# Reworked tail of the last quad of row tiles, with the closing work shared across engines and the Pool loop's stores moved earlier

A Trainium2 kernel in raw Bass, reviewed for correctness before it was run.

## The reference

~~~python
import numpy as np
import jax
import jax.numpy as jnp
def _softmax(x, axis=-1):
    return jax.nn.softmax(x, axis=axis)
def _gelu(x):
    return jax.nn.gelu(x, approximate=True)
def _silu(x):
    return jax.nn.silu(x)
def _sigmoid(x):
    return jax.nn.sigmoid(x)
def _layernorm(x, axis=-1, eps=1e-05):
    m = jnp.mean(x, axis=axis, keepdims=True)
    v = jnp.var(x, axis=axis, keepdims=True)
    return (x - m) / jnp.sqrt(v + eps)
def _scatter_add(tgt, idx, src, axis=0):
    return tgt.at[idx].add(src)
def _segment_sum(src, seg, n):
    return jax.ops.segment_sum(src, seg, n)
kernel_name = 'mk_adj_resnorm_d1_adj_r2_b0c785'
def setup_inputs(seed: int=0):
    np.random.seed(seed)
    _w = jnp.asarray
    def _rec_inputs():
        import jax
        import jax.numpy as jnp
        _gk = jax.random.key(seed)
        x = -0.0005207 + 1.001 * jax.random.normal(jax.random.fold_in(_gk, 1), (4096, 128), jnp.float32)
        _a = jax.random.bernoulli(jax.random.fold_in(_gk, 2), 0.00390625, (4096, 4096))
        _a = jnp.logical_or(_a, jnp.swapaxes(_a, -1, -2))
        _a = jnp.logical_or(_a, jnp.eye(4096, dtype=bool))
        adj = _a.astype(jnp.int32)
        return (x, adj)
    x, adj = _rec_inputs()
    def _L0_gnn_setup():
        import jax, jax.numpy as jnp
        import numpy as np
        N = 4096
        IN_CH = 128
        HID = 128
        NEG_INF = -1000000000.0
        key = jax.random.key(seed)
        ks = jax.random.split(key, 7)
        inlayer = jax.random.normal(ks[0], (N, IN_CH), dtype=jnp.float32)
        adj_mat = jax.random.randint(ks[1], (N, N), 0, 2, dtype=jnp.int32)
        s0 = (6.0 / (IN_CH + HID)) ** 0.5
        s1 = (6.0 / (HID + 1)) ** 0.5
        W = jax.random.uniform(ks[2], (HID, IN_CH), jnp.float32, -s0, s0)
        w1 = jax.random.uniform(ks[3], (1, HID), jnp.float32, -s1, s1)
        b1 = jax.random.uniform(ks[4], (1,), jnp.float32, -s1, s1)
        w2 = jax.random.uniform(ks[5], (1, HID), jnp.float32, -s1, s1)
        b2 = jax.random.uniform(ks[6], (1,), jnp.float32, -s1, s1)
        return {'inlayer': inlayer, 'adj_mat': adj_mat, 'W': W, 'w1': w1, 'b1': b1, 'w2': w2, 'b2': b2}
    _L0_gnn_all = _L0_gnn_setup()
    _L0_gnn_in = {k: v for k, v in _L0_gnn_all.items() if k in ('W', 'w1', 'b1', 'w2', 'b2')}
    del _L0_gnn_all
    return {'x': x, 'adj': adj, 'L0_gnn_W': _L0_gnn_in['W'], 'L0_gnn_w1': _L0_gnn_in['w1'], 'L0_gnn_b1': _L0_gnn_in['b1'], 'L0_gnn_w2': _L0_gnn_in['w2'], 'L0_gnn_b2': _L0_gnn_in['b2']}
def reference(x, adj, L0_gnn_W, L0_gnn_w1, L0_gnn_b1, L0_gnn_w2, L0_gnn_b2):
    import jax
    import jax.numpy as jnp
    def _L0_gnn_ref(inlayer, adj_mat, W, w1, b1, w2, b2):
        import jax, jax.numpy as jnp
        import numpy as np
        N = 4096
        IN_CH = 128
        HID = 128
        NEG_INF = -1000000000.0
        in_fts = W @ inlayer.T
        f1 = (w1 @ in_fts).T + b1
        f2 = (w2 @ in_fts).T + b2
        logits = f1 + f2.T
        bias_mat = jnp.where(adj_mat > 0, 0.0, NEG_INF).astype(logits.dtype)
        coefs = jax.nn.softmax(jax.nn.leaky_relu(logits) + bias_mat, axis=-1)
        vals = coefs @ inlayer
        return vals
    x = _layernorm(x + _L0_gnn_ref(x, adj, L0_gnn_W, L0_gnn_w1, L0_gnn_b1, L0_gnn_w2, L0_gnn_b2), axis=-1)
    return x
_drawn_inputs = setup_inputs
def setup_inputs(seed=0):
    import zlib
    import numpy as np
    out = dict(_drawn_inputs(seed))
    spreads = {}
    factors = {}
    for name, (base, spread) in spreads.items():
        noise = np.random.default_rng([zlib.crc32(name.encode()), seed]).standard_normal(out[name].shape)
        drawn = base * np.exp(spread * noise) if base else spread * noise
        out[name] = jnp.asarray(drawn.astype(out[name].dtype))
    for name, factor in factors.items():
        out[name] = (out[name] * factor).astype(out[name].dtype)
    return out
~~~

## The kernel before

This version passed the check below.

Parts that the change does not touch are left out, as marked.

~~~python
from contextlib import ExitStack
import concourse.bass as bass
from concourse import mybir
ALU = mybir.AluOpType
ACT = mybir.ActivationFunctionType
F32 = mybir.dt.float32
F16 = mybir.dt.float16
BF16 = mybir.dt.bfloat16
FP8 = mybir.dt.float8e5
I32 = mybir.dt.int32
U32 = mybir.dt.uint32
I8 = mybir.dt.int8
AX_X = mybir.AxisListType.X
P = 128
SQ = 32
NEG_SLOPE = 0.01
NEG_INF = 1.0e9
EPS = 1.0e-5
SCALE = 64.0
LOW = 2048.0
TINY = 2.0 ** -60
F2_SPAN = 13.8
F_ABS = 31.0
X_MAX = 510.0
X_MIN = 0.25
EDGE = -68.0
MINUS = 0x3C3C3C3C
PLUS = 0x80808080
def gat_kernel(nc, x, adj, W, w1, b1, w2, b2, out):
    N, D = x.shape
    NT = N // P
    QT = 4
    NQ = NT // QT
    A = P // SQ
    JA = N // A
    NK = JA // SQ
    KB = 4
    NB = NK // KB
    G = P // SQ
    DV = D + 1
    BCH = 4
    CN = NK // BCH
    NXB = NK // KB
    TB = G * JA
# ... lines 45 to 49 left out
    with ExitStack() as ctx:
        def sb(name, shape, dt):
            return ctx.enter_context(nc.sbuf_tensor(name, shape, dt))
        def sem(name):
            return ctx.enter_context(nc.semaphore(name))
# ... lines 55 to 101 left out
        gsum = sb("gsum", [P, NT], F32)
        mrow = sb("mrow", [P, NT], F32)
        ea = sb("ea", [P, 2, NT], F32)
        ac = sb("ac", [P, 2, NT], F32)
        xt8 = sb("xt8", [P, NB], F32)
        xt1 = sb("xt1", [P, 1], F32)
        xeps = sb("xeps", [P, DV], F32)
        ntot = sb("ntot", [P, QT, DV], F32)
        rec = sb("rec", [P, QT], F32)
        bns = sb("bns", [P, 2, QT, 6], F32)
        mv = sb("mv", [P, 2, QT, 2], F32)
        vpe = sb("vpe", [P, QT], F32)
        mhalf = sb("mhalf", [P, QT], F32)
        rstd = sb("rstd", [P, 2, QT], F32)
        nmr = sb("nmr", [P, 2, QT], F32)
        own = sb("own", [P, 3, QT], F32)
        rec_l, vpe_l, rstd_l = (own[:, i] for i in range(3))
        gnmax = sb("gnmax", [P, 1], F32)
        gden = sb("gden", [P, 1], F32)
        ps = ctx.enter_context(nc.psum_tensor("ps", [P, 8, 512], F32))
        STAT_BANK = (3, 7)
        FIRST = 3
        w_in = sem("w_in")
        w12_in = sem("w12_in")
        b12_in = sem("b12_in")
        xl_in = [sem(f"xl_in{i}") for i in range(BCH)]
        xn_in = sem("xn_in")
        nat_in = [sem(f"nat_in{i}") for i in range(QT)]
        ident_zero = sem("ident_zero")
        same_step = sem("same_step")
        consts_ready = sem("consts_ready")
        pick_ready = sem("pick_ready")
# ... lines 134 to 163 left out
        rows_ready = sem("rows_ready")
        row_step = sem("row_step")
        ea_ready = sem("ea_ready")
        y_act = sem("y_act")
        y_ready = [sem(f"y_ready{m}") for m in range(2)]
        hi_ready = [sem(f"hi_ready{m}") for m in range(2)]
        table_ready = [sem(f"table_ready{m}") for m in range(2)]
        xt1_ready = sem("xt1_ready")
        xsum_made = sem("xsum_made")
        xeps_ready = sem("xeps_ready")
        sign_ready = sem("sign_ready")
        cast_done = sem("cast_done")
        comb_done = sem("comb_done")
        turn_done = sem("turn_done")
        plus_ready = sem("plus_ready")
        sums_made = sem("sums_made")
        sums_out = sem("sums_out")
        sums_added = sem("sums_added")
        low_lifted = sem("low_lifted")
        total_ready = sem("total_ready")
        rec_ready = sem("rec_ready")
        y_done = sem("y_done")
        bn_step = sem("bn_step")
        mv_ready = sem("mv_ready")
        pool_step = sem("pool_step")
        rstd_ready = sem("rstd_ready")
        out_ready = sem("out_ready")
        last_step = sem("last_step")
        last_var_ready = sem("last_var_ready")
        last_rstd_ready = sem("last_rstd_ready")
        last_ready = sem("last_ready")
        last_stored = sem("last_stored")
        out_stored = [sem(f"out_stored{i}") for i in range(2)]
        flag_ready = sem("flag_ready")
        g_adj_in = sem("g_adj_in")
        g_f2_made = sem("g_f2_made")
        g_f2_ready = sem("g_f2_ready")
        g_step = sem("g_step")
        g_max_ready = sem("g_max_ready")
        g_exp_ready = sem("g_exp_ready")
        g_turned = sem("g_turned")
        g_pt_ready = sem("g_pt_ready")
        g_sum_made = sem("g_sum_made")
        g_out_ready = sem("g_out_ready")
        g_rstd = sem("g_rstd")
        g_stored = sem("g_stored")
        steps_begun = {e.engine: sem(f"steps_begun_{n}") for n, e in
# ... lines 211 to 216 left out
        EARLY = 4
        AHEAD = 3
        block = ctx.enter_context(nc.Block())
        def fast(eng):
            eng.wait_ge(flag_ready, 1)
            return eng.value_load(flag[0:1, 0:1], min_val=0, max_val=1)
        def apart(eng):
            eng.sem_inc(steps_begun[eng.engine], 1)
        def load_x(eng, a, h):
            bs = slice(h * NB // BCH, (h + 1) * NB // BCH)
            eng.dma_start(xl[a * SQ:(a + 1) * SQ, :].rearrange("r (b n) -> r b n", b=NB)[:, bs],
                          x_cols[a][:, bs]).then_inc(xl_in[h], 16)
        def load_part(eng, t, c, a):
            dst = nat[a * SQ:(a + 1) * SQ, c, :].rearrange("s (g c) -> s g c", g=G)
            eng.dma_start(dst, adj_v[t, a]).then_inc(nat_in[c], 16)
        @block.sync
        def _(sp):
            def load_near(t, c):
                for a in range(A // 2):
                    load_part(sp, t, c, a)
            def load_tile(q, c):
                sp.wait_ge(cast_done, QT * q + c - QT + 1)
                apart(sp)
                load_near(QT * q + c, c)
            sp.dma_start(wsb[0:P // 2, :], W[0:P // 2, :]).then_inc(w_in, 16)
            for a in range(A // 2):
                load_x(sp, a, 0)
            for h in range(1, BCH):
                for a in range(A // 2):
                    load_x(sp, a, h)
            for t in range(QT):
                load_near(t, t)
            for c in range(AHEAD):
                load_tile(1, c)
            go = fast(sp)
            with sp.If(go):
                def load_quad(q, first=0):
                    for c in range(first, QT):
                        load_tile(q, c)
                load_quad(1, first=AHEAD)
                load_quad(2)
                load_quad(3)
                with sp.Fori(2, NQ // 2) as turn:
                    load_quad(2 * turn)
                    load_quad(2 * turn + 1)
                sp.wait_ge(out_ready, NQ - 1)
                for g in range(G):
                    sp.dma_start(out_g[NQ - 2, g], ybt[g * SQ:(g + 1) * SQ, 0]).then_inc(last_stored, 16)
                for c in range(QT):
                    sp.wait_ge(last_ready, c + 1)
                    for g in range(G):
                        sp.dma_start(out_g[NQ - 1, g][:, c],
                                     post[g * SQ:(g + 1) * SQ, 1, 0, c, 0:D]).then_inc(last_stored, 16)
                sp.wait_ge(out_stored[0], 16 * G * (NQ // 2 - 1))
                sp.wait_ge(out_stored[1], 16 * G * (NQ // 2 - 1))
                sp.wait_ge(last_stored, 16 * G * (QT + 1))
            with sp.Else():
                for c in range(QT):
                    sp.wait_ge(nat_in[c], 16 * A * (2 if c < AHEAD else 1))
                sp.wait_ge(cast_done, EARLY)
                with sp.Fori(0, NQ) as q:
                    for c in range(QT):
                        for g in range(G):
                            sp.dma_start(nat[g * SQ:(g + 1) * SQ, 0, :], adj_g[QT * q + c, g]).then_inc(g_adj_in, 16)
                        sp.wait_ge(g_out_ready, QT * q + c + 1)
                        apart(sp)
                        for g in range(G):
                            sp.dma_start(out_g[q, g][:, c],
                                         ybt[g * SQ:(g + 1) * SQ, 1, 0, :]).then_inc(g_stored, 16)
                        sp.wait_ge(g_stored, 16 * G * (QT * q + c + 1))
                        apart(sp)
            sp.nop()
        @block.gpsimd
        def _(pool):
# ... lines 291 to 303 left out
            pool.affine_select(out=same[:, :], in_=same[:, :], compare_op=ALU.is_ge, fill=0.0, base=0,
                               pattern=[[-SQ, A], [0, SQ]], channel_multiplier=1).then_inc(same_step, 1)
            pool.wait_ge(same_step, 2)
            pool.affine_select(out=same[:, :], in_=same[:, :], compare_op=ALU.is_ge, fill=0.0, base=SQ - 1,
                               pattern=[[SQ, A], [0, SQ]], channel_multiplier=-1).then_inc(consts_ready, 1)
            pool.wait_ge(f1_made, 2)
            pool.wait_ge(cast_done, 3)
            for g in range(G):
                pool.dma_start(xn[g * SQ:(g + 1) * SQ, :, :], x_g[g]).then_inc(xn_in, 16)
            pool.wait_ge(f1n_ready, G)
            pool.wait_ge(gst_ready, 2)
            pool.tensor_scalar(gsum[:, :], f1n[:, :], gst[:, 0:1], None, ALU.add).then_inc(row_step, 1)
            pool.tensor_scalar(ea[:, 1, :], f1n[:, :], NEG_SLOPE, None, ALU.mult).then_inc(row_step, 1)
            pool.wait_ge(row_step, 2)
            pool.tensor_scalar(mrow[:, :], gsum[:, :], 0.0, NEG_SLOPE, ALU.min, ALU.mult).then_inc(row_step, 1)
            pool.tensor_scalar(ea[:, 0, :], gsum[:, :], 0.0, None, ALU.max).then_inc(row_step, 1)
            pool.wait_ge(row_step, 4)
            pool.tensor_tensor(mrow[:, :], mrow[:, :], ea[:, 0, :], ALU.add).then_inc(row_step, 1)
            pool.wait_ge(row_step, 5)
            pool.tensor_tensor(ea[:, 0, :], gsum[:, :], mrow[:, :], ALU.subtract)
            pool.tensor_tensor(ea[:, 1, :], ea[:, 1, :], mrow[:, :], ALU.subtract).then_inc(ea_ready, 1)
            pool.tensor_tensor(rng[:, 0:1], gst[:, 0:1], gst[:, 1:2], ALU.add).then_inc(rng_step, 1)
            pool.tensor_scalar(rng[:, 1:2], gst[:, 0:1], gst[:, 1:2], None, ALU.max).then_inc(rng_step, 1)
            pool.wait_ge(rng_step, 2)
            pool.tensor_tensor(rng[:, 1:2], rng[:, 1:2], gst[:, 2:3], ALU.add).then_inc(rng_step, 1)
            pool.tensor_scalar(rng[:, 0:1], rng[:, 0:1], F2_SPAN, None, ALU.is_le).then_inc(rng_step, 1)
            pool.tensor_scalar(rng[:, 2:3], gst[:, 3:4], X_MAX ** 2, None, ALU.is_le).then_inc(rng_step, 1)
            pool.tensor_scalar(rng[:, 3:4], gst[:, 3:4], X_MIN ** 2 * NK * D, None, ALU.is_ge).then_inc(rng_step, 1)
            pool.wait_ge(rng_step, 6)
            pool.tensor_scalar(rng[:, 1:2], rng[:, 1:2], F_ABS, None, ALU.is_le).then_inc(rng_step, 1)
            pool.tensor_tensor(rng[:, 2:3], rng[:, 2:3], rng[:, 3:4], ALU.mult).then_inc(rng_step, 1)
            pool.wait_ge(rng_step, 8)
            pool.tensor_tensor(rng[:, 0:1], rng[:, 0:1], rng[:, 1:2], ALU.mult).then_inc(rng_step, 1)
            pool.wait_ge(rng_step, 9)
            pool.tensor_scalar(flag[:, :], rng[:, 0:1], rng[:, 2:3], None, ALU.mult).then_inc(flag_ready, 1)
            go = fast(pool)
            with pool.If(go):
                def rows(q, s):
                    pool.wait_ge(mv_ready, q + 1)
                    apart(pool)
                    pool.tensor_scalar(nmr[:, s], mv[:, s, :, 0], -1.0, None, ALU.mult)
                    pool.tensor_scalar(vpe[:, :], mv[:, s, :, 1], EPS, None, ALU.add).then_inc(pool_step, 1)
                    pool.wait_ge(pool_step, 2 * q + 1)
                    pool.tensor_tensor(rstd[:, s], vpe[:, :], mhalf[:, :], ALU.pow).then_inc(pool_step, 1)
                    pool.wait_ge(pool_step, 2 * q + 2)
                    pool.tensor_tensor(nmr[:, s], nmr[:, s], rstd[:, s], ALU.mult).then_inc(rstd_ready, 1)
                def store(q, s):
                    pool.wait_ge(out_ready, q + 1)
                    apart(pool)
                    for g in range(G):
                        pool.dma_start(out_g[q, g], ybt[g * SQ:(g + 1) * SQ, s]).then_inc(out_stored[s], 16)
                rows(0, 0)
                with pool.Fori(1, NQ // 2) as turn:
                    rows(2 * turn - 1, 1)
                    store(2 * turn - 2, 0)
                    rows(2 * turn, 0)
                    store(2 * turn - 1, 1)
                for c in range(QT):
                    pool.wait_ge(last_var_ready, c + 1)
                    pool.tensor_tensor(rstd_l[:, c:c + 1], vpe_l[:, c:c + 1], mhalf[:, 0:1],
                                       ALU.pow).then_inc(last_rstd_ready, 1)
            with pool.Else():
                with pool.Fori(0, NT) as t:
                    pool.wait_ge(mv_ready, t + 1)
                    apart(pool)
                    pool.tensor_scalar(vpe[:, 0:1], mv[:, 0, 0, 1:2], EPS, None, ALU.add).then_inc(pool_step, 1)
                    pool.wait_ge(pool_step, t + 1)
                    pool.tensor_tensor(rstd[:, 0, 0:1], vpe[:, 0:1], mhalf[:, 0:1], ALU.pow).then_inc(g_rstd, 1)
            pool.nop()
        @block.scalar
        def _(act):
            act.dma_start(wsb[P // 2:P, :], W[P // 2:P, :]).then_inc(w_in, 16)
            for h in range(BCH):
                for a in range(A // 2, A):
                    load_x(act, a, h)
            def load_far(t, c):
                for a in range(A // 2, A):
                    load_part(act, t, c, a)
            def signs(t, c, between=None):
                for g in range(G):
                    ins = act.activation(sgn[:, c, g * JA:(g + 1) * JA], f2b[:, :], ACT.Sign,
                                         bias=nf1l[:, bass.ds(G * t + g, 1)], scale=-1.0)
                    if g == 1 and between:
                        between()
                ins.then_inc(sign_ready, 1)
            def xT_out(b):
                act.wait_ge(x_turned, b + 1)
                act.activation(xT[:, b * 512:(b + 1) * 512], ps[:, 4 + b % 2, :], ACT.Copy,
                               accum_out=xt8[:, b:b + 1]).then_inc(xT_ready, 1)
            def f2_sums(n0, n1):
                act.wait_ge(xv_ready, 1)
                for n in range(n0, n1):
                    ins = act.activation(junk[:, n * D:(n + 1) * D], xv[:, n * D:(n + 1) * D], ACT.Copy, accum_out=f2raw[:, n:n + 1])
                ins.then_inc(f2raw_act, 1)
            def square(h):
                act.wait_ge(xl_in[h], 16 * A)
# ... lines 400 to 405 left out
            def scales(m, src):
                act.wait_ge(exp_ready, 2 - m)
                act.activation(cs[:, m, :], src[:, :], ACT.Copy, scale=SCALE * LOW).then_inc(cs_ready[m], 1)
                act.activation(btv[m][:, :, D], src[:, :], ACT.Copy, scale=SCALE).then_inc(den_hi[m], 1)
            def scale_act(h):
                act.wait_ge(cs_ready[0], 1)
                act.wait_ge(table_ready[1], h + 1)
                for i in range(CN):
                    ins = act.activation(ybuf[:, h, i], xl_chunk(h)[:, i], ACT.Copy,
                                         scale=cs[:, 0, h * CN + i:h * CN + i + 1])
                ins.then_inc(y_act, 1)
            def rows_out():
                act.wait_ge(nf1_made, 2)
# ... lines 419 to 480 left out
            act.wait_ge(ea_ready, 1)
            act.activation(ac[:, :, :], ea[:, :, :], ACT.Exp).then_inc(rows_ready, 1)
            act.wait_ge(rows_ready, 1)
            act.activation(ac[:, 0, :], ac[:, 0, :], ACT.Copy, scale=0.5).then_inc(rows_ready, 1)
            go = fast(act)
            with act.If(go):
                def ahead(q, c, n, loaded=False):
# ... lines 488 to 491 left out
                    signs(t, slot)
                def evacuate(q, s, c):
                    act.wait_ge(sums_made, QT * q + c + 1)
                    if c == 0 and not (isinstance(q, int) and q < 2):
                        act.wait_ge(total_ready, q - 1)
                    for m in range(2):
                        ins = act.activation(post[:, s, m, c, :], ps[:, 2 * c + m, 0:2 * DV], ACT.Copy,
                                             scale=ac[:, m, bass.ds(QT * q + c, 1)])
                    ins.then_inc(sums_out, 1)
                def normalise(q, s):
                    act.wait_ge(rstd_ready, q + 1)
                    for c in range(QT):
                        ins = act.activation(ybt[:, s, c, :], ybt[:, s, c, :], ACT.Identity,
                                             bias=nmr[:, s, c:c + 1], scale=rstd[:, s, c:c + 1])
                    ins.then_inc(out_ready, 1)
                LEAD = 6
                def quad(q, s, leads=(LEAD,) * QT):
# ... lines 509 to 515 left out
                ahead(0, 0, 4, True)
                evacuate(0, 0, 0)
                ahead(0, 1, 4, True)
                evacuate(0, 0, 1)
                ahead(0, 2, 4, True)
                evacuate(0, 0, 2)
                ahead(0, 3, 4)
                ahead(0, 3, 5)
                evacuate(0, 0, 3)
                ahead(0, 3, 6)
                quad(1, 1)
                with act.Fori(1, NQ // 2 - 1) as turn:
                    quad(2 * turn, 0)
                    quad(2 * turn + 1, 1)
                quad(NQ - 2, 0, (LEAD,) * 2)
                for c in range(QT):
                    evacuate(NQ - 1, 1, c)
                    if c == 2:
                        normalise(NQ - 2, 0)
            with act.Else():
                P_nat = sgn[:, :].rearrange("p t n -> p (t n)").bitcast(F32)
                with act.Fori(0, NT) as t:
                    act.wait_ge(g_max_ready, t + 1)
                    act.activation(P_nat, P_nat, ACT.Exp, bias=gnmax[:, 0:1],
                                   accum_out=gden[:, 0:1]).then_inc(g_exp_ready, 1)
            act.nop()
        @block.vector
        def _(dve):
            def xv_product(h):
                dve.wait_ge(xl_in[h], 16 * A)
                dve.tensor_tensor(xv_chunk(h), xl_chunk(h), v2_rows, ALU.mult).then_inc(xv_ready, 1)
            def f2_sum(h):
                dve.wait_ge(xv_ready, h + 1)
                dve.tensor_reduce(f2raw[:, h * CN:(h + 1) * CN], xv_chunk(h), AX_X, ALU.add).then_inc(f2raw_ready, 1)
            def f2_rows():
                dve.transpose(f2b.rearrange("p (b r k) -> p b k r", r=SQ, k=KB),
                              f2l.rearrange("p (b k o) -> p b k o", k=KB, o=1).to_broadcast([P, NB, KB, SQ])
                              ).then_inc(f2b_ready, 1)
            def spread_f1(part, n0, n1, bank, at):
                w = n1 - n0
                dve.wait_ge(f1_made, part + 1)
                dve.scalar_tensor_tensor(out=f1s[:, :, n0:n1],
                                         in0=ps[:, bank, None, at:at + w].to_broadcast([P, A, w]),
                                         scalar=b12[:, 0:1],
                                         in1=same.rearrange("p (a s) -> p a s", a=A)[:, :, 0:1].to_broadcast([P, A, w]),
                                         op0=ALU.add, op1=ALU.mult).then_inc(f1s_ready, 1)
            def stat_max(j, c0, c1):
                w = c1 - c0
# ... lines 564 to 567 left out
                dve.tensor_scalar(stdiag[0:w, c0:c1], ident[0:w, 0:w], stmax[0:w, j:j + 1], None,
                                  ALU.mult).then_inc(diag_ready, 1)
            def stat_out(j, c0, c1):
                dve.wait_ge(gst_made, j + 1)
                dve.tensor_copy(gst[:, c0:c1], ps[:, STAT_BANK[j], 64 + c0:64 + c1]).then_inc(gst_ready, 1)
                dve.wait_ge(gst_ready, j + 1)
            def scale_x(m, h):
                part = slice(h * CN, (h + 1) * CN)
                dve.tensor_tensor(ybuf[:, h], xl_chunk(h), cs[:, m, part, None].to_broadcast([P, CN, D]),
                                  ALU.mult).then_inc(y_ready[m], 1)
            def low_x(m, h):
                part = slice(h * CN, (h + 1) * CN)
                dve.wait_ge(hi_ready[m], h + 1)
                dve.scalar_tensor_tensor(out=btv[m][:, part, DV:DV + D], in0=btv[m][:, part, 0:D], scalar=-LOW,
                                         in1=ybuf[:, h], op0=ALU.mult, op1=ALU.add).then_inc(table_ready[m], 1)
            def low_den(m):
                dve.wait_ge(den_hi[m], 1)
                dve.scalar_tensor_tensor(out=btv[m][:, :, DV + D], in0=btv[m][:, :, D], scalar=-LOW, in1=cs[:, m, :],
                                         op0=ALU.mult, op1=ALU.add).then_inc(den_ready[m], 1)
            def cast(t, c, q):
                dve.wait_ge(nat_in[c], 16 * A * (q + 1))
                dve.tensor_scalar(mn[:, c % 2], nat[:, c], 0, EDGE, ALU.is_gt, ALU.mult).then_inc(cast_done, 1)
            def combine(t, c):
                dve.wait_ge(cast_done, t + 1)
# ... lines 592 to 683 left out
            with dve.If(go):
# ... lines 685 to 690 left out
                def moments(q, s):
                    if isinstance(q, int) and q == 0:
                        dve.wait_ge(xn_in, 16 * G)
                        dve.wait_ge(xeps_ready, 1)
                    dve.wait_ge(sums_out, QT * (q + 1))
                    dve.tensor_tensor(post[:, s, 0], post[:, s, 0], post[:, s, 1], ALU.add).then_inc(sums_added, 1)
                    dve.wait_ge(sums_added, q + 1)
                    dve.tensor_tensor(post[:, s, 1, :, 0:DV], post[:, s, 0, :, DV:2 * DV],
                                      xeps[:, None, :].to_broadcast([P, QT, DV]), ALU.add).then_inc(low_lifted, 1)
                    dve.wait_ge(low_lifted, q + 1)
                    dve.scalar_tensor_tensor(out=ntot[:, :, :], in0=post[:, s, 1, :, 0:DV], scalar=1.0 / LOW,
                                             in1=post[:, s, 0, :, 0:DV], op0=ALU.mult,
                                             op1=ALU.add).then_inc(total_ready, 1)
                    dve.wait_ge(total_ready, q + 1)
                    dve.reciprocal(rec[:, :], ntot[:, :, D]).then_inc(rec_ready, 1)
                    dve.wait_ge(rec_ready, q + 1)
                    if not (isinstance(q, int) and q < 2):
                        dve.wait_ge(out_stored[s], 8 * G * (q - s))
                    apart(dve)
                    for c in range(QT):
                        dve.scalar_tensor_tensor(out=ybt[:, s, c, :], in0=ntot[:, c, 0:D], scalar=rec[:, c:c + 1],
                                                 in1=xn[:, bass.ds(QT * q + c, 1), :].rearrange("p o d -> p (o d)"),
                                                 op0=ALU.mult, op1=ALU.add).then_inc(y_done, 1)
                    dve.wait_ge(y_done, QT * (q + 1))
                    for c in range(QT):
                        dve.bn_stats(bns[:, s, c, :], ybt[:, s, c, :]).then_inc(bn_step, 1)
                    dve.wait_ge(bn_step, QT * (q + 1))
                    apart(dve)
                    for c in range(QT):
                        ins = dve.bn_aggr(mv[:, s, c, :], bns[:, s, c, :])
                    ins.then_inc(mv_ready, 1)
                def quad(q, s):
                    pair(2 * q, q, 0)
                    moments(q - 2, s)
                    pair(2 * q + 1, q, 1)
                pair(2, 1, 0)
                pair(3, 1, 1)
                quad(2, 0)
                quad(3, 1)
                with dve.Fori(2, NQ // 2) as turn_q:
                    quad(2 * turn_q, 0)
                    quad(2 * turn_q + 1, 1)
                q, s = NQ - 1, 1
                TAIL = 7
                def finish(c):
                    t = QT * q + c
                    done = TAIL * c
                    def step(ins):
                        nonlocal done
                        done += 1
                        ins.then_inc(last_step, 1)
                        dve.wait_ge(last_step, done)
                    dve.wait_ge(sums_out, t + 1)
                    step(dve.tensor_tensor(post[:, s, 0, c], post[:, s, 0, c], post[:, s, 1, c], ALU.add))
                    step(dve.tensor_tensor(post[:, s, 1, c, 0:DV], post[:, s, 0, c, DV:2 * DV], xeps[:, :], ALU.add))
                    total, rows = post[:, s, 1, c, DV:2 * DV], post[:, s, 0, c, 0:D]
                    step(dve.scalar_tensor_tensor(out=total, in0=post[:, s, 1, c, 0:DV], scalar=1.0 / LOW,
                                                  in1=post[:, s, 0, c, 0:DV], op0=ALU.mult, op1=ALU.add))
                    step(dve.reciprocal(rec_l[:, c:c + 1], total[:, D:DV]))
                    step(dve.scalar_tensor_tensor(out=rows, in0=total[:, 0:D], scalar=rec_l[:, c:c + 1],
                                                  in1=xn[:, t, :], op0=ALU.mult, op1=ALU.add))
                    step(dve.bn_stats(bns[:, s, c, :], rows))
                    step(dve.bn_aggr(mv[:, s, c, :], bns[:, s, c, :]))
                    dve.tensor_scalar(vpe_l[:, c:c + 1], mv[:, s, c, 1:2], EPS, None,
                                      ALU.add).then_inc(last_var_ready, 1)
                def normalise(c):
                    dve.wait_ge(last_rstd_ready, c + 1)
                    rows = post[:, s, 0, c, 0:D]
                    dve.tensor_scalar(rows, rows, mv[:, s, c, 0:1], rstd_l[:, c:c + 1],
                                      ALU.subtract, ALU.mult).then_inc(last_ready, 1)
                moments(NQ - 2, 0)
                dve.wait_ge(rstd_ready, NQ - 2)
                for c in range(QT):
                    finish(c)
                    if c:
                        normalise(c - 1)
                normalise(QT - 1)
            with dve.Else():
                f2r = bt[:, 0].bitcast(F32)[:, 0:N]
                z = bt[:, 1].bitcast(F32)[:, 0:N]
                s_nat = sgn[:, :].rearrange("p t n -> p (t n)").bitcast(F32)
                pT = msk[:, 0:2].rearrange("p t m n -> p (t m n)").bitcast(F32)
                dve.wait_ge(sign_ready, EARLY)
                dve.wait_ge(sums_made, EARLY)
                for j in range(2 * A):
                    dve.wait_ge(g_f2_made, j + 1)
                    dve.tensor_copy(f2r[:, j * 512:(j + 1) * 512].rearrange("p (t g s) -> p t g s", g=G, s=SQ),
                                    ps[:, j % 2, :].rearrange("p (t s g) -> p t g s", g=G, s=SQ)).then_inc(g_f2_ready, 1)
                dve.wait_ge(g_f2_ready, 2 * A)
                dve.wait_ge(xn_in, 16 * G)
                STEPS = 7
                with dve.Fori(0, NT) as t:
                    dve.tensor_scalar(z, f2r, f1n[:, bass.ds(t, 1)], None, ALU.add).then_inc(g_step, 1)
                    dve.wait_ge(g_step, STEPS * t + 1)
                    dve.scalar_tensor_tensor(out=z, in0=z, scalar=NEG_SLOPE, in1=z, op0=ALU.mult,
                                             op1=ALU.max).then_inc(g_step, 1)
                    dve.wait_ge(g_adj_in, 16 * G * (t + 1))
                    dve.tensor_scalar(s_nat.rearrange("p (t g s) -> p t g s", g=G, s=SQ),
                                      nat[:, 0, :].rearrange("p (t s g) -> p t g s", g=G, s=SQ), 0, 1.0,
                                      ALU.is_gt, ALU.subtract).then_inc(g_step, 1)
                    dve.wait_ge(g_step, STEPS * t + 3)
                    dve.scalar_tensor_tensor(out=s_nat, in0=s_nat, scalar=NEG_INF, in1=z, op0=ALU.mult,
                                             op1=ALU.add).then_inc(g_step, 1)
                    dve.wait_ge(g_step, STEPS * t + 4)
                    dve.tensor_reduce(gnmax[:, 0:1], s_nat, AX_X, ALU.max, negate=True).then_inc(g_max_ready, 1)
                    for j in range(NXB):
                        dve.wait_ge(g_turned, NXB * t + j + 1)
                        dve.tensor_copy(pT[:, j * 512:(j + 1) * 512], ps[:, j % 2, :]).then_inc(g_pt_ready, 1)
                    dve.reciprocal(rec[:, 0:1], gden[:, 0:1]).then_inc(g_step, 1)
                    dve.wait_ge(g_step, STEPS * t + 5)
                    dve.wait_ge(g_sum_made, t + 1)
                    dve.scalar_tensor_tensor(out=ybt[:, 0, 0, :], in0=ps[:, 2, 0:D], scalar=rec[:, 0:1],
                                             in1=xn[:, bass.ds(t, 1), :].rearrange("p o d -> p (o d)"),
                                             op0=ALU.mult, op1=ALU.add).then_inc(g_step, 1)
                    dve.wait_ge(g_step, STEPS * t + 6)
                    dve.bn_stats(bns[:, 0, 0, :], ybt[:, 0, 0, :]).then_inc(g_step, 1)
                    dve.wait_ge(g_step, STEPS * t + 7)
                    apart(dve)
                    dve.bn_aggr(mv[:, 0, 0, :], bns[:, 0, 0, :]).then_inc(mv_ready, 1)
                    dve.wait_ge(g_rstd, t + 1)
                    apart(dve)
                    dve.tensor_scalar(ybt[:, 1, 0, :], ybt[:, 0, 0, :], mv[:, 0, 0, 0:1], rstd[:, 0, 0:1],
                                      ALU.subtract, ALU.mult).then_inc(g_out_ready, 1)
            dve.nop()
        @block.tensor
        def _(pe):
# ... lines 817 to 870 left out
            f1_columns(7)
            def edge_sums(c, m, n0=0, n1=NK):
                for n in range(n0, n1):
                    ins = pe.matmul(ps[:, 2 * c + m, 0:2 * DV], mask_f[c][m][:, n // KB, n % KB, :], btv[m][:, n, :],
# ... lines 875 to 879 left out
            def plus_sums(h, tiles):
                for t in tiles:
                    pe.wait_ge(plus_ready, t + 1)
                    ins = chunk_sums(t, 0, h)
                    if h == BCH - 1:
                        ins.then_inc(sums_made, 1)
            pe.wait_ge(turn_done, 1)
            pe.wait_ge(den_ready[1], 1)
# ... lines 888 to 911 left out
            plus_sums(1, [2])
            plus_sums(2, range(3))
            pe.wait_ge(gst_ready, 2)
            pe.wait_ge(nf1l_ready, 2)
            pe.wait_ge(turn_done, 4)
            edge_sums(3, 1)
            plus_sums(3, range(3))
            for h in range(BCH):
                plus_sums(h, [3])
            go = fast(pe)
            with pe.If(go):
                def tile(t, c):
                    pe.wait_ge(sums_out, t - QT + 1)
                    pe.wait_ge(turn_done, t + 1)
                    apart(pe)
                    edge_sums(c, 1)
                    pe.wait_ge(plus_ready, t + 1)
                    apart(pe)
                    edge_sums(c, 0).then_inc(sums_made, 1)
                with pe.Fori(1, NQ) as q:
                    for c in range(QT):
                        tile(QT * q + c, c)
            with pe.Else():
                P_nat = sgn[:, :].rearrange("p t n -> p (t n)").bitcast(F32)
                pT = msk[:, 0:2].rearrange("p t m n -> p (t m n)").bitcast(F32)
                for j in range(2 * A):
                    a, half = j // 2, j % 2
                    if j >= 2:
                        pe.wait_ge(g_f2_ready, j - 1)
                    pe.matmul(ps[:, j % 2, :], ident[:, a * SQ:a * SQ + 1].to_broadcast([P, P]),
                              f2b[:, half * 512:(half + 1) * 512], start=True, stop=True).then_inc(g_f2_made, 1)
                pe.wait_ge(g_f2_ready, 2 * A)
                pe.wait_ge(xn_in, 16 * G)
                with pe.Fori(0, NT) as t:
                    pe.wait_ge(g_exp_ready, t + 1)
                    for j in range(NXB):
                        if j >= 2:
                            pe.wait_ge(g_pt_ready, NXB * t + j - 1)
                        for k in range(KB):
                            n = j * KB + k
                            ins = pe.transpose(ps[:, j % 2, k * P:(k + 1) * P], P_nat[:, n * P:(n + 1) * P], ident[:, :])
                        ins.then_inc(g_turned, 1)
                    pe.wait_ge(g_pt_ready, NXB * t + NXB)
                    for n in range(NK):
                        ins = pe.matmul(ps[:, 2, 0:D], pT[:, n * P:(n + 1) * P], xn[:, n, :],
                                        start=(n == 0), stop=(n == NK - 1))
                    ins.then_inc(g_sum_made, 1)
            pe.nop()
_INS = ["x", "adj", "L0_gnn_W", "L0_gnn_w1", "L0_gnn_b1", "L0_gnn_w2", "L0_gnn_b2"]
def kernel(**inputs):
# ... lines 962 to 966 left out
    for name in _INS:
        a = np.ascontiguousarray(inputs[name])
        arrays[f"in_{name}"] = a
        args.append(nc.dram_tensor(f"in_{name}", a.shape, mybir.dt.from_np(a.dtype), kind="ExternalInput").ap())
    out = nc.dram_tensor("out", inputs["x"].shape, F32, kind="ExternalOutput").ap()
# ... lines 972 to 975 left out
~~~

## The change

The change shortens the end of the fast path. In the last quad, tiles 0 and 1 are finished as a pair. Tiles 2 and 3 have their minus sums evacuated by ScalarE while the PE still accumulates their plus sums, which VectorE then folds in straight from PSUM. ScalarE normalises tiles 0 to 2 with a bias that Pool computes, VectorE normalises tile 3, and the last stores are split between the SP and ACT queues. In the steady loop, Pool now issues each quad's store before it works on the next quad's row statistics.

~~~diff
--- before.py
+++ after.py
@@ -113,10 +113,10 @@
         vpe = sb("vpe", [P, QT], F32)
         mhalf = sb("mhalf", [P, QT], F32)
         rstd = sb("rstd", [P, 2, QT], F32)
         nmr = sb("nmr", [P, 2, QT], F32)
-        own = sb("own", [P, 3, QT], F32)
-        rec_l, vpe_l, rstd_l = (own[:, i] for i in range(3))
+        own = sb("own", [P, 4, QT], F32)
+        rec_l, vpe_l, rstd_l, nmr_l = (own[:, i] for i in range(4))
         gnmax = sb("gnmax", [P, 1], F32)
         gden = sb("gden", [P, 1], F32)
         ps = ctx.enter_context(nc.psum_tensor("ps", [P, 8, 512], F32))
         STAT_BANK = (3, 7)
@@ -175,8 +175,9 @@
         cast_done = sem("cast_done")
         comb_done = sem("comb_done")
         turn_done = sem("turn_done")
         plus_ready = sem("plus_ready")
+        minus_made = sem("minus_made")
         sums_made = sem("sums_made")
         sums_out = sem("sums_out")
         sums_added = sem("sums_added")
         low_lifted = sem("low_lifted")
@@ -191,8 +192,10 @@
         last_step = sem("last_step")
         last_var_ready = sem("last_var_ready")
         last_rstd_ready = sem("last_rstd_ready")
         last_ready = sem("last_ready")
+        last_scale_step = sem("last_scale_step")
+        tile_ready = sem("tile_ready")
         last_stored = sem("last_stored")
         out_stored = [sem(f"out_stored{i}") for i in range(2)]
         flag_ready = sem("flag_ready")
         g_adj_in = sem("g_adj_in")
@@ -228,8 +231,11 @@
                           x_cols[a][:, bs]).then_inc(xl_in[h], 16)
         def load_part(eng, t, c, a):
             dst = nat[a * SQ:(a + 1) * SQ, c, :].rearrange("s (g c) -> s g c", g=G)
             eng.dma_start(dst, adj_v[t, a]).then_inc(nat_in[c], 16)
+        def store_last(eng, c, w, g):
+            eng.dma_start(out_g[NQ - 1, g][:, c:c + w],
+                          post[g * SQ:(g + 1) * SQ, 1, 0, c:c + w, 0:D]).then_inc(last_stored, 16)
         @block.sync
         def _(sp):
             def load_near(t, c):
                 for a in range(A // 2):
@@ -261,16 +267,18 @@
                     load_quad(2 * turn + 1)
                 sp.wait_ge(out_ready, NQ - 1)
                 for g in range(G):
                     sp.dma_start(out_g[NQ - 2, g], ybt[g * SQ:(g + 1) * SQ, 0]).then_inc(last_stored, 16)
-                for c in range(QT):
-                    sp.wait_ge(last_ready, c + 1)
+                for i, (c, w) in enumerate(((0, 2), (2, 1))):
+                    sp.wait_ge(last_ready, i + 1)
                     for g in range(G):
-                        sp.dma_start(out_g[NQ - 1, g][:, c],
-                                     post[g * SQ:(g + 1) * SQ, 1, 0, c, 0:D]).then_inc(last_stored, 16)
+                        store_last(sp, c, w, g)
+                sp.wait_ge(tile_ready, 1)
+                for g in range(G // 2):
+                    store_last(sp, QT - 1, 1, g)
                 sp.wait_ge(out_stored[0], 16 * G * (NQ // 2 - 1))
                 sp.wait_ge(out_stored[1], 16 * G * (NQ // 2 - 1))
-                sp.wait_ge(last_stored, 16 * G * (QT + 1))
+                sp.wait_ge(last_stored, 16 * G * 4)
             with sp.Else():
                 for c in range(QT):
                     sp.wait_ge(nat_in[c], 16 * A * (2 if c < AHEAD else 1))
                 sp.wait_ge(cast_done, EARLY)
@@ -353,16 +361,23 @@
                     for g in range(G):
                         pool.dma_start(out_g[q, g], ybt[g * SQ:(g + 1) * SQ, s]).then_inc(out_stored[s], 16)
                 rows(0, 0)
                 with pool.Fori(1, NQ // 2) as turn:
+                    store(2 * turn - 2, 0)
                     rows(2 * turn - 1, 1)
-                    store(2 * turn - 2, 0)
+                    store(2 * turn - 1, 1)
                     rows(2 * turn, 0)
-                    store(2 * turn - 1, 1)
-                for c in range(QT):
-                    pool.wait_ge(last_var_ready, c + 1)
-                    pool.tensor_tensor(rstd_l[:, c:c + 1], vpe_l[:, c:c + 1], mhalf[:, 0:1],
+                for i, (c, w) in enumerate(((0, 2), (2, 1), (3, 1))):
+                    pool.wait_ge(last_var_ready, i + 1)
+                    pool.tensor_tensor(rstd_l[:, c:c + w], vpe_l[:, c:c + w], mhalf[:, 0:w],
                                        ALU.pow).then_inc(last_rstd_ready, 1)
+                    if c < QT - 1:
+                        pool.tensor_scalar(nmr_l[:, c:c + w], mv[:, 1, c:c + w, 0], -1.0, None,
+                                           ALU.mult).then_inc(last_scale_step, 1)
+                        pool.wait_ge(last_scale_step, 2 * i + 1)
+                        pool.wait_ge(last_rstd_ready, i + 1)
+                        pool.tensor_tensor(nmr_l[:, c:c + w], nmr_l[:, c:c + w], rstd_l[:, c:c + w],
+                                           ALU.mult).then_inc(last_scale_step, 1)
             with pool.Else():
                 with pool.Fori(0, NT) as t:
                     pool.wait_ge(mv_ready, t + 1)
                     apart(pool)
@@ -527,12 +542,30 @@
                 with act.Fori(1, NQ // 2 - 1) as turn:
                     quad(2 * turn, 0)
                     quad(2 * turn + 1, 1)
                 quad(NQ - 2, 0, (LEAD,) * 2)
-                for c in range(QT):
-                    evacuate(NQ - 1, 1, c)
-                    if c == 2:
-                        normalise(NQ - 2, 0)
+                def evacuate_minus(c):
+                    t = NT - QT + c
+                    act.wait_ge(minus_made, t - EARLY + 1)
+                    act.activation(post[:, 1, 1, c, :], ps[:, 2 * c + 1, 0:2 * DV], ACT.Copy,
+                                   scale=ac[:, 1, t:t + 1]).then_inc(sums_out, 1)
+                def normalise_last(i, c, w):
+                    act.wait_ge(last_scale_step, 2 * (i + 1))
+                    for k in range(c, c + w):
+                        rows = post[:, 1, 0, k, 0:D]
+                        ins = act.activation(rows, rows, ACT.Identity, bias=nmr_l[:, k:k + 1],
+                                             scale=rstd_l[:, k:k + 1])
+                    ins.then_inc(last_ready, 1)
+                evacuate(NQ - 1, 1, 0)
+                evacuate(NQ - 1, 1, 1)
+                evacuate_minus(2)
+                normalise(NQ - 2, 0)
+                normalise_last(0, 0, 2)
+                evacuate_minus(3)
+                normalise_last(1, 2, 1)
+                act.wait_ge(tile_ready, 1)
+                for g in range(G // 2, G):
+                    store_last(act, QT - 1, 1, g)
             with act.Else():
                 P_nat = sgn[:, :].rearrange("p t n -> p (t n)").bitcast(F32)
                 with act.Fori(0, NT) as t:
                     act.wait_ge(g_max_ready, t + 1)
@@ -730,42 +763,66 @@
                 with dve.Fori(2, NQ // 2) as turn_q:
                     quad(2 * turn_q, 0)
                     quad(2 * turn_q + 1, 1)
                 q, s = NQ - 1, 1
-                TAIL = 7
-                def finish(c):
+                steps = 0
+                def step(ins):
+                    nonlocal steps
+                    steps += 1
+                    ins.then_inc(last_step, 1)
+                def finish(c, w):
+                    total, rows = post[:, s, 1, c:c + w, DV:2 * DV], post[:, s, 0, c:c + w, 0:D]
+                    step(dve.scalar_tensor_tensor(out=total, in0=low_part(c, w), scalar=1.0 / LOW,
+                                                  in1=post[:, s, 0, c:c + w, 0:DV], op0=ALU.mult, op1=ALU.add))
+                    dve.wait_ge(last_step, steps)
+                    step(dve.reciprocal(rec_l[:, c:c + w], total[:, :, D]))
+                    dve.wait_ge(last_step, steps)
+                    for i in range(w):
+                        step(dve.scalar_tensor_tensor(out=rows[:, i], in0=total[:, i, 0:D],
+                                                      scalar=rec_l[:, c + i:c + i + 1], in1=xn[:, QT * q + c + i, :],
+                                                      op0=ALU.mult, op1=ALU.add))
+                    dve.wait_ge(last_step, steps)
+                    for i in range(w):
+                        step(dve.bn_stats(bns[:, s, c + i, :], rows[:, i]))
+                    dve.wait_ge(last_step, steps)
+                    for i in range(w):
+                        step(dve.bn_aggr(mv[:, s, c + i, :], bns[:, s, c + i, :]))
+                    dve.wait_ge(last_step, steps)
+                    dve.tensor_scalar(vpe_l[:, c:c + w], mv[:, s, c:c + w, 1], EPS, None,
+                                      ALU.add).then_inc(last_var_ready, 1)
+                def low_part(c, w):
+                    return post[:, s, 1, c:c + w, 0:DV] if c == 0 else post[:, s, 0, c:c + w, DV:2 * DV]
+                def lift(c):
+                    dve.wait_ge(sums_out, QT * q + c + 1)
+                    low = post[:, s, 1, c, DV:2 * DV]
+                    step(dve.tensor_tensor(low, low, xeps[:, :], ALU.add))
+                def join(c):
                     t = QT * q + c
-                    done = TAIL * c
-                    def step(ins):
-                        nonlocal done
-                        done += 1
-                        ins.then_inc(last_step, 1)
-                        dve.wait_ge(last_step, done)
-                    dve.wait_ge(sums_out, t + 1)
-                    step(dve.tensor_tensor(post[:, s, 0, c], post[:, s, 0, c], post[:, s, 1, c], ALU.add))
-                    step(dve.tensor_tensor(post[:, s, 1, c, 0:DV], post[:, s, 0, c, DV:2 * DV], xeps[:, :], ALU.add))
-                    total, rows = post[:, s, 1, c, DV:2 * DV], post[:, s, 0, c, 0:D]
-                    step(dve.scalar_tensor_tensor(out=total, in0=post[:, s, 1, c, 0:DV], scalar=1.0 / LOW,
-                                                  in1=post[:, s, 0, c, 0:DV], op0=ALU.mult, op1=ALU.add))
-                    step(dve.reciprocal(rec_l[:, c:c + 1], total[:, D:DV]))
-                    step(dve.scalar_tensor_tensor(out=rows, in0=total[:, 0:D], scalar=rec_l[:, c:c + 1],
-                                                  in1=xn[:, t, :], op0=ALU.mult, op1=ALU.add))
-                    step(dve.bn_stats(bns[:, s, c, :], rows))
-                    step(dve.bn_aggr(mv[:, s, c, :], bns[:, s, c, :]))
-                    dve.tensor_scalar(vpe_l[:, c:c + 1], mv[:, s, c, 1:2], EPS, None,
-                                      ALU.add).then_inc(last_var_ready, 1)
-                def normalise(c):
-                    dve.wait_ge(last_rstd_ready, c + 1)
-                    rows = post[:, s, 0, c, 0:D]
-                    dve.tensor_scalar(rows, rows, mv[:, s, c, 0:1], rstd_l[:, c:c + 1],
-                                      ALU.subtract, ALU.mult).then_inc(last_ready, 1)
+                    dve.wait_ge(sums_made, t + 1)
+                    dve.wait_ge(last_step, steps)
+                    step(dve.scalar_tensor_tensor(out=post[:, s, 0, c], in0=ps[:, 2 * c, 0:2 * DV],
+                                                  scalar=ac[:, 0, t:t + 1], in1=post[:, s, 1, c], op0=ALU.mult,
+                                                  op1=ALU.add))
+                    dve.wait_ge(last_step, steps)
                 moments(NQ - 2, 0)
                 dve.wait_ge(rstd_ready, NQ - 2)
-                for c in range(QT):
-                    finish(c)
-                    if c:
-                        normalise(c - 1)
-                normalise(QT - 1)
+                dve.wait_ge(sums_out, QT * q + 2)
+                step(dve.tensor_tensor(post[:, s, 0, 0:2], post[:, s, 0, 0:2], post[:, s, 1, 0:2], ALU.add))
+                dve.wait_ge(last_step, steps)
+                step(dve.tensor_tensor(post[:, s, 1, 0:2, 0:DV], post[:, s, 0, 0:2, DV:2 * DV],
+                                       xeps[:, None, :].to_broadcast([P, 2, DV]), ALU.add))
+                dve.wait_ge(last_step, steps)
+                finish(0, 2)
+                lift(2)
+                join(2)
+                finish(2, 1)
+                lift(3)
+                join(3)
+                finish(3, 1)
+                dve.wait_ge(last_rstd_ready, 3)
+                rows = post[:, s, 0, QT - 1, 0:D]
+                dve.tensor_scalar(rows, rows, mv[:, s, QT - 1, 0:1], rstd_l[:, QT - 1:QT], ALU.subtract,
+                                  ALU.mult).then_inc(tile_ready, 1)
             with dve.Else():
                 f2r = bt[:, 0].bitcast(F32)[:, 0:N]
                 z = bt[:, 1].bitcast(F32)[:, 0:N]
                 s_nat = sgn[:, :].rearrange("p t n -> p (t n)").bitcast(F32)
@@ -923,9 +980,9 @@
                 def tile(t, c):
                     pe.wait_ge(sums_out, t - QT + 1)
                     pe.wait_ge(turn_done, t + 1)
                     apart(pe)
-                    edge_sums(c, 1)
+                    edge_sums(c, 1).then_inc(minus_made, 1)
                     pe.wait_ge(plus_ready, t + 1)
                     apart(pe)
                     edge_sums(c, 0).then_inc(sums_made, 1)
                 with pe.Fori(1, NQ) as q:
~~~

## The check

The check is the build for the chip, then a run in the instruction-level simulator with its race detector on. The run must end, and the outputs must be finite and agree with the reference within bounds. The ways it can end:

A. it passes
B. a data race: two accesses to the same memory (SBUF, PSUM or DRAM) that nothing orders, a PSUM bank conflict among them
C. a semaphore race: a wait that different increments can meet, or an increment or clear that is not ordered with a wait and can change what the wait sees
D. deadlock or hang: instructions wait on each other for ever, whether the build finds the cycle, the simulator stops, or the run times out
E. NaN or inf turns up in an output or on the way
F. wrong values: finite, but they differ from the reference by more than the check allows
G. a read of memory that was never written or still holds another tile's data, or an access out of bounds
H. the build refuses the kernel: no space, an operand or instruction that the hardware rules do not allow, or a check of the builder such as low-precision accumulation
I. the chip stops the program with an error

## The review, before the run

Constants: NT=32, QT=4, NQ=8, G=4, EARLY=4. The last quad is q=7, slot s=1, tiles 28 to 31.

**PSUM banks in the tail.** This is the riskiest area. `edge_sums(c, 1).then_inc(minus_made, 1)` runs for tiles 4 to 31, so after tile t the count is t-3. `evacuate_minus` waits for `t - EARLY + 1`, which is 27 and 28 for tiles 30 and 31.
- ScalarE reads bank 2c+1 (5, then 7) while the PE writes bank 2c (4, then 6). These are different banks.
- `join` reads bank 4 or 6 after `dve.wait_ge(sums_made, t + 1)`, and the PE never writes that bank again.
- `join` has one PSUM input only; its scalar and `in1` are in SBUF.

**Meaning of `sums_out`.** For tiles 30 and 31 it now covers only the minus half. The PE waits for at most 28 and `moments(6)` for 28. Only `lift` waits for 31 and 32, and it touches only `post[:, 1, 1, c]`.

**`post` slot 1.** `evacuate(7, 1, 0)` waits for `total_ready` ≥ 6, so `moments(5)` has finished with the slot. The later `evacuate_minus` calls follow it on the same queue. While VectorE works on one tile, ScalarE writes columns of another.

**`ac` read by VectorE.** This is a new cross-engine read. ScalarE's earlier evacuations already read `ac`, and their `sums_out` increments reach VectorE before `join`, so the order carries over. Nothing writes `ac` afterwards.

**Arithmetic.** `lift` adds `xeps` to the low half of the minus part. `join` then adds plus·`ac0`, and `finish` takes low/LOW + high. For c=0, `low_part` points at `post[:, s, 1, 0:2, 0:DV]`, which the explicit pair code fills with low + `xeps`. Both forms match the old formula. `total` is complete and waited for before `rows` overwrites its source.

**Same-engine ordering on VectorE.** Every dependent step has `dve.wait_ge(last_step, steps)` before it, and the counter is static. `lift` leaves its wait to `join`, which has it. `mv` and `bns` slot 1 are free after `rstd_ready` ≥ 6.

**Pool tail.** `last_var_ready` gets three increments for waits 1, 2 and 3. `last_scale_step` gets 1 and 2, then 3 and 4; Pool waits for 1 and 3, ScalarE for 2 and 4. Pool waits for `last_rstd_ready` before the multiply, so ScalarE's read of `rstd_l` is covered through `last_scale_step`. VectorE waits for `last_rstd_ready` ≥ 3 for tile 3.

**Pool loop order.** The order is now rows(0), store(0), rows(1), store(1), up to rows(6).
- store(q) needs `normalise(q)`, which needs only rows(q). No cycle appears.
- Overwriting `nmr[:, s]` in rows(q) follows store(q-1), whose `out_ready` ≥ q implies `normalise(q-2)` is done.
- `moments(6)` needs `out_stored[0]` ≥ 192, which stores 0, 2 and 4 provide.

**ScalarE queue against VectorE.** `evacuate_minus(2)` precedes `normalise(6)`, so `lift(2)` is not blocked. `evacuate_minus(3)` sits behind `normalise_last(0, 0, 2)`, which needs only `finish(0, 2)` and Pool. `normalise_last(1, 2, 1)` needs `finish(2, 1)`, which runs before `lift(3)`. No cycle.

**Stores.** `last_ready` gets two increments and `tile_ready` one. The DMAs on `last_stored` are 4+4+4+2+2 = 16, which gives 256 = `16 * G * 4`. The ACT-issued half counts in that total, which SP awaits.

**Shapes and space.** `total[:, :, D]`, `mv[:, s, c:c + w, 1]` and `rec_l[:, c:c + w]` are all [P, w]. The DMAs are [32, w, 128] on both sides. `own` grows by 16 bytes per partition, and three semaphores are added.

**Least trusted place.** The split evacuation in `evacuate_minus`/`join` deserves the least trust, because `sums_out` changed meaning there. The consumers of the count listed above hold.

Chances: A 88%, B 4%, C 1%, D 2%, E 0.5%, F 2%, G 0.5%, H 1.5%, I 0.5%.

Forecast: A

## The result

The version passed the check. It also gave the right result on a Trainium2 chip.

## An earlier try

An earlier version of this change failed with a semaphore race:

~~~text
SemaphoreRace: DVE (I-2162) increments semaphore 183:last_ready from 2 to 3 and is not ordered after SP (I-275)'s wait for it >= 2, which can be met by Activation (I-1483) (incremented it to 2) and also by this update: on hardware the wait may pass after either.
~~~

From that version to this one:

~~~diff
--- before.py
+++ after.py
@@ -188,18 +188,19 @@
         mv_ready = sem("mv_ready")
         pool_step = sem("pool_step")
         rstd_ready = sem("rstd_ready")
         out_ready = sem("out_ready")
         last_step = sem("last_step")
         last_var_ready = sem("last_var_ready")
         last_rstd_ready = sem("last_rstd_ready")
         last_ready = sem("last_ready")
         last_scale_step = sem("last_scale_step")
+        tile_ready = sem("tile_ready")
         last_stored = sem("last_stored")
         out_stored = [sem(f"out_stored{i}") for i in range(2)]
         flag_ready = sem("flag_ready")
         g_adj_in = sem("g_adj_in")
         g_f2_made = sem("g_f2_made")
         g_f2_ready = sem("g_f2_ready")
         g_step = sem("g_step")
         g_max_ready = sem("g_max_ready")
         g_exp_ready = sem("g_exp_ready")
@@ -265,19 +266,19 @@
                     load_quad(2 * turn)
                     load_quad(2 * turn + 1)
                 sp.wait_ge(out_ready, NQ - 1)
                 for g in range(G):
                     sp.dma_start(out_g[NQ - 2, g], ybt[g * SQ:(g + 1) * SQ, 0]).then_inc(last_stored, 16)
                 for i, (c, w) in enumerate(((0, 2), (2, 1))):
                     sp.wait_ge(last_ready, i + 1)
                     for g in range(G):
                         store_last(sp, c, w, g)
-                sp.wait_ge(last_ready, 3)
+                sp.wait_ge(tile_ready, 1)
                 for g in range(G // 2):
                     store_last(sp, QT - 1, 1, g)
                 sp.wait_ge(out_stored[0], 16 * G * (NQ // 2 - 1))
                 sp.wait_ge(out_stored[1], 16 * G * (NQ // 2 - 1))
                 sp.wait_ge(last_stored, 16 * G * 4)
             with sp.Else():
                 for c in range(QT):
                     sp.wait_ge(nat_in[c], 16 * A * (2 if c < AHEAD else 1))
                 sp.wait_ge(cast_done, EARLY)
@@ -555,19 +556,19 @@
                                              scale=rstd_l[:, k:k + 1])
                     ins.then_inc(last_ready, 1)
                 evacuate(NQ - 1, 1, 0)
                 evacuate(NQ - 1, 1, 1)
                 evacuate_minus(2)
                 normalise(NQ - 2, 0)
                 normalise_last(0, 0, 2)
                 evacuate_minus(3)
                 normalise_last(1, 2, 1)
-                act.wait_ge(last_ready, 3)
+                act.wait_ge(tile_ready, 1)
                 for g in range(G // 2, G):
                     store_last(act, QT - 1, 1, g)
             with act.Else():
                 P_nat = sgn[:, :].rearrange("p t n -> p (t n)").bitcast(F32)
                 with act.Fori(0, NT) as t:
                     act.wait_ge(g_max_ready, t + 1)
                     act.activation(P_nat, P_nat, ACT.Exp, bias=gnmax[:, 0:1],
                                    accum_out=gden[:, 0:1]).then_inc(g_exp_ready, 1)
             act.nop()
@@ -814,19 +815,19 @@
                 lift(2)
                 join(2)
                 finish(2, 1)
                 lift(3)
                 join(3)
                 finish(3, 1)
                 dve.wait_ge(last_rstd_ready, 3)
                 rows = post[:, s, 0, QT - 1, 0:D]
                 dve.tensor_scalar(rows, rows, mv[:, s, QT - 1, 0:1], rstd_l[:, QT - 1:QT], ALU.subtract,
-                                  ALU.mult).then_inc(last_ready, 1)
+                                  ALU.mult).then_inc(tile_ready, 1)
             with dve.Else():
                 f2r = bt[:, 0].bitcast(F32)[:, 0:N]
                 z = bt[:, 1].bitcast(F32)[:, 0:N]
                 s_nat = sgn[:, :].rearrange("p t n -> p (t n)").bitcast(F32)
                 pT = msk[:, 0:2].rearrange("p t m n -> p (t m n)").bitcast(F32)
                 dve.wait_ge(sign_ready, EARLY)
                 dve.wait_ge(sums_made, EARLY)
                 for j in range(2 * A):
                     dve.wait_ge(g_f2_made, j + 1)
~~~

## Which parts matter

Each of these was run through the same check:

- the change without its part at lines 265 to 365 (from `for c in range(QT):`) of the kernel before: deadlocked ("DeadlockException: Deadlock detected! / simulate(): machine quiescent with 12 timeline(s) still parked — deadlock: /   core 0 I-1479: parked on SemWait { wait: SyncWait { sync_type: semaphore, id: 184, ant_name: Some("last_scale_step"), wait_mode: sem_ge_imm, wait_value: Some(2), wait_reg: None }, receive_overhead_ns: 8 }")
- the change without its part at lines 531 to 534 (from `for c in range(QT):`) of the kernel before: deadlocked ("DeadlockException: Deadlock detected! / simulate(): machine quiescent with 5 timeline(s) still parked — deadlock: /   core 0 I-270: parked on SemWait { wait: SyncWait { sync_type: semaphore, id: 183, ant_name: Some("last_ready"), wait_mode: sem_ge_imm, wait_value: Some(1), wait_reg: None }, receive_overhead_ns: 0 }")
- the change without its part at lines 734 to 927 (from `TAIL = 7`) of the kernel before: read memory that it had not written, or went out of bounds ("RuntimeError: Attempt to read data for sbuf tensor own (id: 57) accessed memory that's partially uninitialized")

## Why

The version passed, and it also gave the right result on the chip. The place that had failed before is the signal that releases the last quad's stores, and the earlier try shows why.

**One counter, one producer.** In the earlier try ScalarE's two `normalise_last` calls and VectorE's closing `tensor_scalar` all raised `last_ready`. ScalarE's second increment waits for `last_scale_step` at 4, and VectorE's waits for `last_rstd_ready` at 3. Neither of these two increments waits for the other. SP's wait for 2 was meant to mean that tile 2 is normalised, but ScalarE's first increment plus VectorE's could also meet it. SP could then store tile 2 before `normalise_last(1, 2, 1)` had run. The tool reported exactly that wait and those two engines. Now VectorE's instruction ends in `ALU.mult).then_inc(tile_ready, 1)`. `last_ready` is raised by ScalarE alone, in queue order, so 1 means the pair and 2 means tile 2. Tile 3's stores on both queues follow `wait_ge(tile_ready, 1)`.

**Matching counts across engines.** The runs with a part left out show how tightly the parts are joined.
- Without the SP and Pool part, no line raises `last_scale_step`. The only wait for 2 on it is ScalarE's first `normalise_last`, after `evacuate_minus(2)` and `normalise(NQ - 2, 0)`. The printed wait value is 2.
- Without the ScalarE part, nothing raises `last_ready`. SP parks on value 1, after the stores of quad 6.
- Without the VectorE and PE part, the earlier `finish(0)` writes only column 0 of `vpe_l` before its first `last_var_ready`. Pool's first trip then reads `vpe_l[:, c:c + w]` with w = 2. Column 1 of that slice of `own` is not yet written, which fits the reported read.

So the first `last_var_ready` must stand for two tiles, as `finish(0, 2)` makes it.

**PSUM.** `minus_made` rises once for each of tiles 4 to 31, so waits of 27 and 28 mean the minus sums of tiles 30 and 31 are complete. ScalarE then reads bank 5 or 7 while the PE may be filling bank 4 or 6. `join` reads bank 4 or 6 after `dve.wait_ge(sums_made, t + 1)`. Had it relied on `sums_out`, it could have read while the PE was still writing, since for tiles 30 and 31 that count now follows the minus half alone (not run). The PE waits for `sums_out` only up to 28, so the changed meaning of counts 31 and 32 does not reach it.

**Numbers.** `lift` adds `xeps` to the low half of the minus part, and `join` adds the scaled plus part. `finish` takes the low half from slot half 0 for tiles 2 and 3, and from the separately lifted copy for the pair. Using one source for both would have dropped `xeps` from the pair or read the wrong half for the others (not run).

**Pool's loop.** Stores 0, 2 and 4 give 192 on `out_stored[0]`, which is what `moments(6)` asks for.

**Not settled.** The PSUM split and the reordered Pool loop were not isolated by a run of their own. They rest on the pass and on reading. Part of ScalarE's `quad` is not printed, so where `normalise` stands in its queue during the steady loop cannot be checked line by line.

## On a chip

The skill page on PSUM says that two engines on one bank and quadrant at the same time raise an error and mostly return wrong data to a reader. The check counts a PSUM bank conflict as a data race, and it reported none. Here the banks and waits in the code keep them apart, and the one reported chip run was right; other timings rest on the code's ordering alone.

## The review in hindsight

The forecast was right. What decided it was closing the listed consumers of `sums_out` after its meaning changed, and counting `minus_made` to 27 and 28; both agree with the pass.

The thinnest step was "`last_ready` gets two increments and `tile_ready` one." It counts correctly but never says who raises them. The earlier try failed with the same three signals on one counter, and its total was also right. The check that matters is that all increments of `last_ready` come from ScalarE in order, visible in `normalise_last` and in VectorE's `then_inc(tile_ready, 1)`. The review's chance of 1% for a semaphore race was not backed by that step.

"store(q) needs `normalise(q)`, which needs only rows(q)" is also stronger than the text allows. `normalise` stands in ScalarE's queue behind other work, part of which is not printed. The run bore the conclusion out.

## What to carry to other kernels

When work that signals through one semaphore is divided between two engines, check who makes each increment, not just the total. An intermediate wait is sound only if no other engine's increment can stand in for the one it means; otherwise order that increment after the wait, or give the second engine its own semaphore. When tiles are grouped, check that one increment covers every column the consumer now reads, since Pool's two-column read failed against a producer that signalled after one.
